# A change to a kernel

A Trainium2 kernel in raw Bass. Each change is traced through the code before it is run; then its result is given, and at the end why.

## The inputs

From the reference program:

~~~python
kernel_name = 'mk_gnn_preln_d4_gnn_r8_7b6047'
~~~

The reference program's inputs, by name, type and shape:

~~~text
x: float32 [6250, 128]
src: int32 [200000]
dst: int32 [200000]
edge_attr_20: float32 [200000, 20]
edge_type_64: int32 [200000]
edge_weight1: float32 [200000, 1]
L0_gnn_W1: float32 [128, 128]
L0_gnn_b1: float32 [128]
L0_gnn_W2: float32 [128, 128]
L0_gnn_b2: float32 [128]
L1_gnn_W_in: float32 [128, 128]
L1_gnn_W_f1: float32 [20, 128]
L1_gnn_b_f1: float32 [128]
L1_gnn_W_f2: float32 [128, 128]
L1_gnn_b_f2: float32 [128]
L1_gnn_W_o1: float32 [128, 128]
L1_gnn_b_o1: float32 [128]
L1_gnn_W_o2: float32 [128, 128]
L1_gnn_b_o2: float32 [128]
L2_gnn_Wl: float32 [128, 128]
L2_gnn_bl: float32 [128]
L2_gnn_Wr: float32 [128, 128]
L2_gnn_br: float32 [128]
L2_gnn_We: float32 [1, 128]
L2_gnn_att: float32 [128]
L2_gnn_bias_out: float32 [128]
L2_gnn_bn_gamma: float32 [128]
L2_gnn_bn_beta: float32 [128]
L3_gnn_rel_embed_weight: float32 [64, 128]
L3_gnn_W: float32 [128, 128]
~~~

## The kernel

This version passes the check below. Parts that the changes do not touch are left out, as marked.

~~~python
from contextlib import ExitStack
import concourse.bass as bass
from concourse import mybir
F32 = mybir.dt.float32
BF16 = mybir.dt.bfloat16
I32 = mybir.dt.int32
ALU = mybir.AluOpType
ACT = mybir.ActivationFunctionType
AX = mybir.AxisListType.X
P = 128
NODES = 6250
D = 128
EDGES = 200000
RBF = 20
NTYPE = 64
LOG2 = 0.6931471805599453
WIN = (NODES + P - 1) // P
WP = WIN + 1
LAST = NODES - (WIN - 1) * P
KG = 4
GE = KG * P
U = 4
NG = (EDGES // GE + 1 + WIN + U - 1) // U * U
T = 10
NCH = (EDGES + GE + P * T - 1) // (P * T)
J = NCH * T
EP = P * J
FULL = EDGES // J
REST = EDGES - FULL * J
RW = 4
C_WT, C_SRC, C_DST, C_TYPE = 0, 1, 2, 3
TURNS = NG // (2 * U)
MW = 132
M_SRC, M_DST, M_TYPE = 128, 129, 130
NOWHERE = WP * P
BIG = 2.0 ** 100
LOW = -(2.0 ** 90)
FAR = float(1 << 22)
# ... lines 39 to 45 stand in the diff
        self.counts = {}
    def __call__(self, sem):
        return self.counts.get(sem.name, 0)
    def cleared(self, sems):
        for sem in sems:
            self.counts[sem.name] = 0
    def passed(self, n, *sems):
        for sem in sems:
            self.counts[sem.name] = self(sem) + n
def program(nc, x, src, dst, attr, etype, weight, W1, b1, W2, b2, W_in, W_f1, b_f1, W_f2, b_f2,
            W_o1, b_o1, W_o2, b_o2, Wl, bl, Wr, br, We, att, bias_out, bn_g, bn_b, rel, WT3, out):
    since = Since()
    top = ExitStack()
    def sb(stack, name, shape, dt=F32):
        return stack.enter_context(nc.sbuf_tensor(name, shape, dt))
    def pb(stack, name, shape, dt=F32):
        return stack.enter_context(nc.psum_tensor(name, shape, dt))
    def sem(name, stack=top):
        return stack.enter_context(nc.semaphore(name))
    def dram(name, shape, dt=F32):
        return nc.dram_tensor(name, shape, dt, kind="Internal").ap()
    with top:
        erec = dram("edge_records", [2 * EP, RW])
        eattr = dram("edge_attributes", [2 * EP, RBF])
        esrc = dram("edge_sources", [2 * EP, 1], I32)
        epos = dram("edge_positions", [2 * EP, 1], I32)
        tpos = dram("target_positions", [EP, 1], I32)
        mrec = dram("message_records", [EP, MW])
        table3 = dram("split_table", [WP * P, 3 * D], BF16)
# ... lines 75 to 80 stand in the diff
        ident = sb(top, "ident", [P, P])
        ident_b = sb(top, "ident_b", [P, P], BF16)
        apart_b = sb(top, "apart_b", [P, P], BF16)
        before = sb(top, "before", [P, P])
        ones = sb(top, "ones", [P, P])
        ones_b = sb(top, "ones_b", [P, P], BF16)
        glist = [sb(top, f"glist{o}", [1, 2, NL], I32) for o in range(2)]
        gbase = [sb(top, f"gbase{o}", [P, NL]) for o in range(2)]
        gsame = [sb(top, f"gsame{o}", [P, NL]) for o in range(2)]
        gfresh = [sb(top, f"gfresh{o}", [P, NL]) for o in range(2)]
        weights = {}
        for name, w in dict(W1=W1, W2=W2, W_in=W_in, W_f2=W_f2, W_o1=W_o1, W_o2=W_o2, Wl=Wl, Wr=Wr,
                            WT3=WT3).items():
            weights[name] = sb(top, "w_" + name, [P, D]), w
        w_f1 = sb(top, "w_f1", [RBF, D])
        rows = {}
        for name, b in dict(b1=b1, b2=b2, b_o1=b_o1, b_o2=b_o2, bl=bl, br=br).items():
            rows[name] = sb(top, "row_" + name, [1, D]), b
        wide = {}
# ... lines 100 to 116 stand in the diff
                for t, w in weights.values():
                    sp.dma_start(t[:, :], w).then_inc(loaded, 16)
                for t, b in rows.values():
                    sp.dma_start(t[:, :], b.rearrange("(a n) -> a n", a=1)).then_inc(loaded, 16)
                for t, b in wide.values():
                    b = b if len(b.shape) == 2 else b.rearrange("(a n) -> a n", a=1)
# ... lines 123 to 143 stand in the diff
                nc.vector.tensor_copy(ident_b[:, :], ident[:, :]).then_inc(cast, 1)
                nc.vector.tensor_scalar(apart_b[:, :], ident[:, :], BIG, -BIG, ALU.mult, ALU.add).then_inc(cast, 1)
# ... lines 146 to 162 stand in the diff
        k.src_win = k.staging[:, :].bitcast(BF16)[:, 0:J]
        k.src_id, k.src_base = k.staging_t[:, 0:NG], k.staging_t[:, NG:2 * NG]
        k.attr_copied = sem("attr_copied")
        pack_edges(k)
        k.xs = sb(top, "xs", [P, WIN, D])
        k.hs = sb(top, "hs", [P, WIN, D])
        k.acc = sb(top, "acc", [P, WP, MW])
        k.near = sb(top, "near", [P, WP, 3 * D], BF16)
        k.stat = [sb(top, f"stat{i}", [P, WIN]) for i in range(2)]
        k.top, k.stored, k.begun, k.loading = top, stored, sem("begun"), sem("loading")
        k.stage = {n: sem(n) for n in (
            "staged", "turned", "turned_sb", "multiplied", "epilogued", "bulk_act", "bulk_pe",
            "rel_ready", "onehot_ready", "onehot_turned", "onehotT_ready", "summed", "added",
            "attr_turned", "attrT_ready", "hidden_ready", "size_ready", "exps_ready", "logs_ready", "positive_ready",
# ... lines 177 to 184 stand in the diff
        publish(k, k.hs, True)
        segment_sums(k, 0)
        node_product(k, "W1", "b1", k.hs, k.hs, "relu", add=k.acc)
        node_product(k, "W2", "b2", k.hs, k.xs, "add")
        layernorm_relu(k)
        node_product(k, "W_in", None, k.hs, k.hs, "copy")
# ... lines 191 to 203 left out
            split_near(k, right)
        clear(k)
        attention(k, 0)
        clear(k)
        gat_output(k)
        layernorm_relu(k)
# ... lines 210 to 216 stand in the diff
class Kit:
    pass
def split3(nc, link, hi, mid, lo, source, rest):
    link(nc.vector.tensor_copy(hi, source))
    link(nc.vector.tensor_tensor(rest, source, hi, ALU.subtract))
    link(nc.vector.tensor_copy(mid, rest))
    link(nc.vector.tensor_tensor(rest, rest, mid, ALU.subtract))
    link(nc.vector.tensor_copy(lo, rest))
def pack_edges(k):
    nc, link, sem, sb = k.nc, k.link, k.sem, k.sb
# ... lines 227 to 268 left out
            def _(pool):
                ri = rec[:, :, :].bitcast(I32)
                for i, col in ((1, C_DST), (0, C_SRC), (2, C_TYPE)):
                    pool.wait_ge(end_in[i], 48)
                    nc.gpsimd.tensor_copy(ri[:, :, col], ends[i][:, :]).then_inc(packed, 1)
                pool.wait_ge(end_in[3], 48)
                nc.gpsimd.tensor_copy(rec[:, :, C_WT], e_wt[:, :]).then_inc(packed, 1)
            @block.scalar
            def _(act):
                act.wait_ge(windowed, 2)
                for w in range(WP + 1):
                    act.wait_ge(signed, w)
                    nc.scalar.activation(seen[1][:, :], win[1][:, :], ACT.Sign, bias=k.half_less[:, w:w + 1],
                                         accum_out=signs[:, w:w + 1]).then_inc(signed, 1)
# ... lines 283 to 328 left out
        past = sb(own, "past", [GP, KG, WIN])
# ... lines 330 to 345 left out
            def _(pool):
                pool.iota(gi_i[:, :], pattern=[[1, KG]], base=0, channel_multiplier=KG).then_inc(numbered, 1)
# ... lines 348 to 398 left out
        part, part_to = sb(own, "part", [P, T, RW]), sb(own, "part_to", [P, T], I32)
# ... lines 400 to 409 left out
            def _(pe):
                nc.tensor.matmul(k.psum[0][:, 0:WP], k.before[:, :], own_count[0][:, :], start=True, stop=True).then_inc(earlier, 1)
# ... lines 412 to 479 left out
            def _(pe):
                nc.tensor.matmul(k.psum[0][:, 0:WP], k.before[:, :], own_count[1][:, :], start=True, stop=True).then_inc(earlier, 1)
            @block.vector
            def _(dve):
                link(dve, nc.vector.memset(k.src_id, -1.0))
                link(dve, nc.vector.memset(k.src_base, 0.0))
                nc.vector.tensor_copy(by_turn(k.src_id), k.iota_f[:, 0:WP])
                dve.wait_ge(earlier, 2)
                link(dve, nc.vector.scalar_tensor_tensor(by_turn(k.src_base), k.psum[0][:, 0:WP], -1.0, first[1][:, :],
                                                         ALU.add, ALU.add))
def load_nodes(k):
    nc, link, xs = k.nc, k.link, k.xs
# ... lines 492 to 496 left out
        def _(dve):
            nc.vector.memset(xs[:, WIN - 1, :], 0.0).then_inc(zeroed, 1)
            dve.wait_ge(x_in, 1)
            link(dve, nc.vector.tensor_copy(k.valid[:, :], valid_i[:, :]))
            link(dve, nc.vector.tensor_scalar(k.valid[:, :], k.valid[:, :], float(LAST), None, ALU.is_lt))
            link(dve, nc.vector.memset(k.near[:, WIN, :], 0.0))
        @block.gpsimd
        def _(pool):
            pool.iota(valid_i[:, :], pattern=[[0, 1]], base=0, channel_multiplier=1).then_inc(x_in, 1)
        @block.sync
        def _(sp):
            sp.wait_ge(zeroed, 1)
            sp.wait_ge(x_in, 1)
            sp.dma_start(xs[:, 0:WIN - 1, :], k.x[0:(WIN - 1) * P, :].rearrange("(w p) d -> p w d", p=P)).then_inc(x_in, 16)
            sp.dma_start(xs[0:LAST, WIN - 1, :], k.x[(WIN - 1) * P:NODES, :]).then_inc(x_in, 16)
            sp.wait_ge(x_in, 33)
def layernorm_relu(k):
    nc, link, xs, hs = k.nc, k.link, k.xs, k.hs
# ... lines 515 to 533 left out
        def _(act):
            act.wait_ge(by_act, b + 1)
            nc.scalar.activation(stat[1][:, :], stat[1][:, :], ACT.Sqrt).then_inc(by_act, 1)
# ... lines 537 to 541 left out
        def _(dve):
            parts = [k.near[:, 0:WIN, i * D:(i + 1) * D] for i in range(3)]
            split3(nc, lambda ins: k.link(dve, ins), *parts, t[:, :, :], k.acc[:, 0:WIN, 0:D])
# ... lines 545 to 562 left out
def node_product(k, W, bias, src, dst, how, add=None):
# ... lines 564 to 613 left out
        def _(act):
            with act.Fori(0, turns) as i:
                act.wait_ge(turned, t + i + 1)
                nc.scalar.activation(k.staging_t[:, :], all_banks[:, 0:n], ACT.Copy).then_inc(turned_sb, 1)
# ... lines 618 to 622 left out
    nc, link, hs = k.nc, k.link, k.hs
# ... lines 624 to 628 left out
        def _(act):
            nc.scalar.activation(soft, hs[:, :, :], ACT.Abs).then_inc(by_act, 1)
            act.wait_ge(by_act, b + 1)
            nc.scalar.activation(soft, soft, ACT.Exp, scale=-1.0).then_inc(by_act, 1)
            act.wait_ge(by_act, b + 2)
            nc.scalar.activation(soft, soft, ACT.Ln, bias=1.0).then_inc(by_act, 1)
        @block.vector
        def _(dve):
            dve.wait_ge(by_act, b + 3)
            link(dve, nc.vector.tensor_scalar(hs[:, :, :], hs[:, :, :], 0.0, -LOG2, ALU.max, ALU.add))
            link(dve, nc.vector.tensor_tensor(hs[:, :, :], hs[:, :, :], soft, ALU.add))
    k.since.passed(3, by_act)
def clear(k):
    sems = [*k.stage.values(), *k.rows_in]
# ... lines 643 to 646 left out
        def _(dve):
            dve.sem_clear(range(nums[0], nums[-1] + 1))
# ... lines 649 to 651 left out
        self.eng, self.kept = eng, {}
    def turn(self):
        self.kept = {}
# ... lines 655 to 662 left out
        self.sems = [k.stage[name] for name in leads]
        self.lead = dict(zip([sem.name for sem in self.sems], leads.values()))
        assert not any(k.since(sem) for sem in self.sems)
        k.since.passed(1, *self.sems)
    def start(self, eng, *sems):
        for sem in sems:
            eng.sem_inc(sem, CREDIT - self.lead[sem.name])
    def wait(self, eng, now, sem, g, a, behind=0):
        eng.wait_ge(sem, now(g, a - behind + 1 + CREDIT - self.lead[sem.name]))
# ... lines 672 to 674 left out
        for lead, stage in stages:
# ... lines 676 to 685 left out
def per_slot(since, sems, each, lead):
    for u, sem in enumerate(sems):
        since.passed(each * in_slot(u, lead), sem)
def window(eng, k, o, g):
    return bass.ds(eng.value_load(k.glist[o][0:1, 0, bass.ds(g, 1)], min_val=0, max_val=WIN), 1)
def first_edge(eng, k, o, g):
    return eng.value_load(k.glist[o][0:1, 1, bass.ds(g, 1)], min_val=0, max_val=EDGES + (EP if o == 0 else 0))
def segment_sums(k, o):
    nc, st = k.nc, k.stage
    rel_ready, onehot_ready, summed, added, kept = (st[x] for x in ("rel_ready", "onehot_ready", "summed", "added", "kept"))
# ... lines 696 to 701 stand in the diff
        rows = k.sb(own, f"sum_rows{o}", [P, U, KG, width])
        rel = k.sb(own, f"sum_rel{o}", [P, U, KG])
# ... lines 704 to 709 stand in the diff
            ranks = k.sb(own, "src_ranks", [P, J])
            pos, pos_i = k.sb(own, "src_pos", [P, J]), k.sb(own, "src_pos_i", [P, J], I32)
            ranked, pos_ready, pos_out = k.sem("src_ranked", own), k.sem("src_pos_ready", own), k.sem("src_pos_out", own)
        with nc.Block() as block:
            @block.sync
            def _(sp):
# ... lines 716 to 726 stand in the diff
                        sp.dma_start(k.epos[half * EP:(half + 1) * EP, :].rearrange("(p j) a -> p (j a)", p=P), pos_i[:, :])\
                            .then_inc(pos_out, 16)
                    sp.wait_ge(pos_out, 32)
            if o == 0:
                @block.gpsimd
                def _(pool):
                    now = Counts(pool)
                    def gather(g, a):
                        u = a % U
                        pool.wait_ge(k.rows_in[u], now(g, s_row[u] + 16 * (a // U + 1), 16 // U))
                        pool.wait_ge(summed, now(g, s_sum + a + 1))
                        pool.sem_inc(k.begun, 1)
                        for q in range(KG):
                            pool.indirect_dma_start(
                                far[:, u, q, :], None, k.table3[:, :],
# ... lines 742 to 749 stand in the diff
                def one_hot(g, a):
# ... lines 751 to 761 stand in the diff
                    dve.wait_ge(summed, now(g, s_sum + U + a + 1))
                    dve.wait_ge(added, now(g, s_add + 2 + a))
                    dve.wait_ge(kept, now(g, s_kept + a + 1))
                    nc.vector.scalar_tensor_tensor(cur[:, u, :], cur[:, (u - 1) % U, :], k.gsame[o][:, bass.ds(g + a, 1)],
                                                   k.psum[a % 2][:, 0:D], ALU.mult, ALU.add).then_inc(added, 1)
                def rank(g, a):
                    w = bass.ds(g, 1)
                    id_col, base_col = k.src_id[:, w], k.src_base[:, w]
                    if a == 0:
                        nc.vector.tensor_scalar(mine[:, :], k.src_win[:, :], id_col, None, ALU.is_equal).then_inc(ranked, 2)
                    elif a == 2:
                        dve.wait_ge(ranked, now(g, 2))
                        nc.vector.tensor_tensor_scan(ranks[:, :], k.ones_b[:, 0:1].to_broadcast([P, J]), mine[:, :], base_col,
                                                     ALU.mult, ALU.add).then_inc(ranked, 2)
# ... lines 776 to 783 left out
                skewed(dve, (HOT, one_hot), (ADD, add), *(((0, lambda g, a: None if isinstance(g, int) else rank(g, a)),) if o == 0 else ()),
                       counts=now, turn=2 * U)
                if o == 0:
                    dve.wait_ge(ranked, NG)
                    nc.vector.tensor_copy(pos_i[:, :], pos[:, :]).then_inc(pos_ready, 1)
            @block.scalar
            def _(act):
                now = Counts(act)
                act.sem_inc(kept, U)
                def keep(g, a):
                    act.wait_ge(added, now(g, s_add + 2 + a + 1))
                    act.sem_inc(k.loading, 1)
                    act.wait_ge(kept, now(g, s_kept + U + a))
# ... lines 797 to 803 stand in the diff
                now = Counts(pe)
                def total(g, a):
                    u = a % U
                    pe.wait_ge(onehot_ready, now(g, s_hot + a + 1))
                    pe.wait_ge(added, now(g, s_add + a + 1))
                    if o == 0:
                        pe.wait_ge(k.pool_done[u], now(g, s_pool[u] + 16 * KG * (a // U + 1), 16 * KG // U))
                    for q in range(KG):
                        for part in range(3 if o == 0 else 1):
                            rhs = far[:, u, q, part * D:(part + 1) * D] if o == 0 else rows[:, u, q, 0:D]
# ... lines 814 to 823 stand in the diff
def filter_messages(k):
    nc, st = k.nc, k.stage
    ATTR, HIDDEN, POSITIVE, HOT, TURN, SOFT, FILTER, MESSAGE = 6, 5, 4, 4, 3, 2, 1, 0
    LOAD, SLOTS = 7, 2 * U
    stages = Stages(k, dict(
        attr_turned=ATTR, attrT_ready=ATTR, hidden_ready=HIDDEN, size_ready=HIDDEN, exps_ready=HIDDEN, logs_ready=HIDDEN,
        positive_ready=POSITIVE, rel_ready=HOT, onehot_ready=HOT, onehot_turned=TURN, onehotT_ready=TURN, soft_ready=SOFT,
        far_ready=FILTER, filter_ready=FILTER, off_ready=MESSAGE, index_ready=MESSAGE, biased=MESSAGE, message_ready=MESSAGE))
    (attr_turned, attrT_ready, hidden_ready, size_ready, exps_ready, logs_ready, positive_ready, rel_ready, onehot_ready,
     onehot_turned, onehotT_ready, soft_ready, far_ready, filter_ready, off_ready, index_ready, biased, message_ready) = \
        stages.sems
    wait, start = stages.wait, stages.start
# ... lines 836 to 839 left out
    with ExitStack() as own:
        sb = lambda name, shape, dt=F32: k.sb(own, name, shape, dt)
        rows, pos = sb("f_rows", [P, SLOTS, KG, RW]), sb("f_pos", [P, SLOTS, KG], I32)
        attr = sb("f_attr", [P, SLOTS, KG, RBF])
        rows_in = [k.sem(f"f_rows_in{u}", own) for u in range(SLOTS)]
        rel, hot = sb("f_rel", [P, SLOTS, KG]), sb("f_hot", [P, U, KG, P], BF16)
        hot_t, attr_t = sb("f_hot_t", [P, U, GE], BF16), sb("f_attr_t", [RBF, 2, GE])
# ... lines 847 to 1001 left out
def near_rows(pe, k, o, g, ps, hot_t, ready, value, stop=True):
# ... lines 1003 to 1006 left out
        for part in range(3):
# ... lines 1008 to 1010 left out
def attention(k, layer):
    nc, st, o = k.nc, k.stage, layer
    HOT, TURN, SCORE, MAX, SUM, ADD = 5, 4, 3, 2, 1, 0
    NEAR = TURN if o == 0 else SCORE
    stages = Stages(k, dict(rel_ready=HOT, kinds_ready=HOT, onehot_ready=HOT, onehot_turned=TURN, onehotT_ready=TURN,
                            edge_term=NEAR, near_ready=NEAR, in1=SCORE, in2=SCORE, in3=SCORE, edge_dot=SCORE, scores=SCORE,
                            spread=MAX, group_max=MAX, exp_in=MAX, weighed=MAX, shrink=MAX, prob_turned=MAX, prob_ready=SUM,
                            summed=SUM, added=ADD))
    (rel_ready, kinds_ready, onehot_ready, onehot_turned, onehotT_ready, edge_term, near_ready, in1, in2, in3, edge_dot,
     scores, spread, group_max, exp_in, weighed, shrink, prob_turned, prob_ready, summed, added) = stages.sems
    wait, start = stages.wait, stages.start
    kept = st["kept"]
    s_pool = k.since(k.pool_done[0])
    assert all(k.since(x) == s_pool for x in k.pool_done) and not any(k.since(x) for x in k.rows_in)
    width, key, other = (RW, C_DST, C_SRC) if o == 0 else (MW, M_SRC, M_DST)
    records = k.erec if o == 0 else k.mrec
    HW = P if o == 0 else P + NTYPE
    We, att = k.wide["We"][0], k.wide["att"][0]
    XW = D + 4
    with ExitStack() as own:
        sb = lambda name, shape, dt=F32: k.sb(own, f"{name}{o}", shape, dt)
        rows, rel, hide = sb("a_rows", [P, U, KG, width]), sb("a_rel", [P, U, KG]), sb("a_hide", [P, U, KG])
        kind = sb("a_kind", [P, U, KG])
        hot, hot_t = sb("a_hot", [P, U, KG, HW], BF16), sb("a_hot_t", [P, U, GE], BF16)
        kind_t = sb("a_kind_t", [NTYPE, 2, GE], BF16) if o else None
        far = sb("a_far", [P, U, KG, XW])
        term = sb("a_term", [P, 2, KG, D])
        work = sb("a_work", [P, KG, D])
        raw, score = sb("a_raw", [P, KG]), sb("a_score", [P, U, KG])
        gmax = sb("a_gmax", [P, 1])
        before, bounded, factor = sb("a_before", [P, U]), sb("a_bounded", [P, U]), sb("a_factor", [P, U])
        cur = sb("a_cur", [P, U, XW])
        prob_t, prob = sb("a_prob_t", [P, 2, GE]), sb("a_prob", [P, 2, GE])
        hot_ps = k.psum[0].bitcast(BF16)
        near_ps, spread_ps, prob_ps, sum_ps = k.psum[1:3], k.psum[3:5], k.psum[5], k.psum[6:8]
        with nc.Block() as block:
# ... lines 1047 to 1050 left out
                def load(g, a):
                    wait(sp, now, scores, g, a, U)
                    e0 = first_edge(sp, k, o, g + a)
                    sp.dma_start(rows[:, a % U, :, :].rearrange("p q c -> p (q c)"),
                                 records[bass.ds(e0, GE), :].rearrange("(p q) c -> p (q c)", q=KG)).then_inc(k.rows_in[a % U], 16)
                def keep(g, a):
                    wait(sp, now, added, g, a)
                    sp.sem_inc(k.loading, 1)
                    sp.wait_ge(kept, now(g, 16 * (U + a), 16))
                    sp.sem_inc(k.loading, 1)
                    w = window(sp, k, o, g + a)
                    sp.dma_start(k.acc[:, w, 0:D + 2], cur[:, a % U, 0:D + 2].unsqueeze(1)).then_inc(kept, 16)
# ... lines 1063 to 1190 left out
            def _(pe):
# ... lines 1192 to 1219 left out
                def rows_near(g, a):
# ... lines 1221 to 1228 left out
                    for q in range(KG):
                        cols = slice(q * P, (q + 1) * P)
# ... lines 1231 to 1233 left out
                        for part in range(3):
                            last = nc.tensor.matmul(near_ps[b][:, cols], kind_t[:, b, cols], k.rel3[:, part * D:(part + 1) * D],
                                                    start=False, stop=part == 2)
                    last.then_inc(near_ready, 1)
                def turn_prob(g, a):
                    b = a % 2
                    wait(pe, now, weighed, g, a)
                    for q in range(KG):
                        last = nc.tensor.transpose(prob_ps[:, q * P:(q + 1) * P], prob_t[:, b, q * P:(q + 1) * P], k.ident[:, :])
                    last.then_inc(prob_turned, 1)
                skewed(pe, (MAX, spreads), *(((SUM, sums), (TURN, turn), (NEAR, rows_near)) if o == 0 else
                                             ((NEAR, rows_near), (SUM, sums), (TURN, turn))),
# ... lines 1246 to 1251 stand in the diff
    b, p = k.since(by_act), k.since(by_pe)
    full = [P, WIN, D]
    spread = lambda t: t.unsqueeze(1).to_broadcast(full)
    with ExitStack() as own:
        part, mean = k.sb(own, "bn_part", [P, D]), k.sb(own, "bn_mean", [P, D])
        scale = k.sb(own, "bn_scale", [P, D])
        with nc.Block() as block:
            @block.vector
            def _(dve):
# ... lines 1261 to 1265 left out
                nc.vector.tensor_tensor(hs[:, :, :], hs[:, :, :], spread(k.wide["bias_out"][0][:, :]), ALU.add).then_inc(by_act, 1)
# ... lines 1267 to 1285 left out
            def _(act):
                act.wait_ge(by_act, b + 1)
                nc.scalar.activation(hs[:, :, :], hs[:, :, :], ACT.Gelu).then_inc(by_act, 1)
                act.wait_ge(by_act, b + 3)
                nc.scalar.activation(scale[:, :], scale[:, :], ACT.Sqrt).then_inc(by_act, 1)
            @block.tensor
            def _(pe):
                for i in range(2):
                    pe.wait_ge(by_pe, p + 2 * i + 1)
                    nc.tensor.matmul(k.psum[0][:, 0:D], k.ones[:, :], part[:, :], start=True, stop=True).then_inc(by_pe, 1)
    k.since.passed(4, by_act, by_pe)
def relation_output(k):
    nc, link, acc, stat = k.nc, k.link, k.acc, k.stat
# ... lines 1299 to 1302 left out
        col, row, top = k.sb(own, "top_col", [P, 1]), k.sb(own, "top_row", [1, 1]), k.sb(own, "top_all", [P, 1])
# ... lines 1304 to 1322 left out
            def _(act):
                act.wait_ge(by_act, b + 1)
                nc.scalar.activation(stat[0][:, :], stat[0][:, :], ACT.Exp).then_inc(by_act, 1)
            @block.tensor
            def _(pe):
                pe.wait_ge(by_pe, p + 1)
                nc.tensor.transpose(k.psum[0][0:1, 0:P], col[:, :], k.ident[:, :]).then_inc(by_pe, 1)
                pe.wait_ge(by_pe, p + 3)
                nc.tensor.matmul(k.psum[1][:, 0:1], k.ones[0:1, :], row[:, :], start=True, stop=True).then_inc(by_pe, 1)
# ... lines 1332 to 1338 left out
        def _(sp):
            sp.dma_start(k.out[0:(WIN - 1) * P, :].rearrange("(w p) d -> p w d", p=P), k.xs[:, 0:WIN - 1, :]).then_inc(out, 16)
            sp.dma_start(k.out[(WIN - 1) * P:NODES, :], k.xs[0:LAST, WIN - 1, :]).then_inc(out, 16)
            sp.wait_ge(out, b + 32)
# ... lines 1343 to 1362 left out
~~~

## The check

Each version is built for the chip and then run in the instruction-level simulator with its race detector on. The run must end, and the outputs must be finite and agree with the reference within bounds. A version can fail by a data race, a semaphore race, a deadlock, NaN or inf, wrong values, a read of memory that it has not written, or a refusal by the build. The simulator fills memory that was never written with NaN and refuses most reads of bytes that still belong to an earlier tile.

## Change 1, to the kernel above

~~~diff
--- before.py
+++ after.py
@@ -39,7 +39,9 @@
 NL = NG + 5 * U
 ATTR_PARTS = [slice(i * EDGES // 8, (i + 1) * EDGES // 8) for i in range(8)]
 LOADS = 6
-CREDIT = 10
+CREDIT = 16
+COLS, COL_DST, COL_HIDE, COL_REL, COL_KIND = 16, 0, 4, 8, 12
+NS = NG + 4 * U
 GP = NL // KG
 class Since:
     def __init__(self):
@@ -75,6 +77,8 @@
         table = dram("node_table", [WP * P, D])
         lists = dram("group_lists", [2, 2, NL], I32)
         bases = dram("group_bases", [2, NL])
+        skeys = dram("source_keys", [NS, 2 * GE], BF16)
+        scols = dram("source_columns", [NS * P, COLS])
         iota_b = sb(top, "iota_b", [P, P], BF16)
         iota_i = sb(top, "iota_i", [P, P], I32)
         iota_f, half_less = sb(top, "iota_f", [P, P]), sb(top, "half_less", [P, WP + 1])
@@ -100,17 +104,19 @@
         for name, b in dict(b_f2=b_f2, We=We, att=att, bias_out=bias_out, bn_g=bn_g, bn_b=bn_b).items():
             wide[name] = sb(top, "wide_" + name, [P, D]), b
         bf1 = sb(top, "bf1", [P, 1])
-        rel_f = sb(top, "rel_f", [NTYPE, D])
-        rel3 = sb(top, "rel3", [NTYPE, 3 * D], BF16)
+        rel_f = sb(top, "rel_f", [P, D])
+        rel2 = sb(top, "rel2", [P, 2 * D], BF16)
+        part_id, part_i = sb(top, "part_id", [P, 2]), sb(top, "part_i", [P, 1], I32)
         staging, staging_t = sb(top, "staging", [P, TILES * D]), sb(top, "staging_t", [P, TILES * D])
-        relr = staging[0:NTYPE, 0:D]
+        relr = staging[:, 0:D]
+        rel_hi, rel_mid, rel_lo = (staging_t[:, i * D:(i + 1) * D].bitcast(BF16)[:, 0:D] for i in range(3))
         loaded, made, cast, chain, stored = (sem(n) for n in ("loaded", "made", "cast", "chain", "stored"))
         linked = [0]
         def link(eng, ins):
             linked[0] += 1
             ins.then_inc(chain, 1)
             eng.wait_ge(chain, linked[0])
-        n_loads = len(weights) + len(rows) + len(wide) + 3
+        n_loads = len(weights) + len(rows) + len(wide) + 4
         with nc.Block() as block:
             @block.sync
             def _(sp):
@@ -123,21 +129,23 @@
                     sp.dma_start(t[:, :], b.broadcast_to([P, D])).then_inc(loaded, 16)
                 sp.dma_start(w_f1[:, :], W_f1).then_inc(loaded, 16)
                 sp.dma_start(bf1[:, :], b_f1.rearrange("(n a) -> n a", a=1)).then_inc(loaded, 16)
-                sp.dma_start(rel_f[:, :], rel).then_inc(loaded, 16)
+                for half in range(2):
+                    sp.dma_start(rel_f[half * NTYPE:(half + 1) * NTYPE, :], rel).then_inc(loaded, 16)
                 sp.wait_ge(loaded, 16 * n_loads)
             @block.gpsimd
             def _(pool):
                 pool.iota(iota_i[:, :], pattern=[[1, P]], base=0, channel_multiplier=0).then_inc(made, 1)
+                pool.iota(part_i[:, :], pattern=[[0, 1]], base=0, channel_multiplier=1).then_inc(made, 1)
                 pool.memset(ident[:, :], 0.0).then_inc(made, 1)
                 pool.memset(before[:, :], 1.0).then_inc(made, 1)
-                pool.wait_ge(made, 3)
+                pool.wait_ge(made, 4)
                 pool.affine_select(out=ident[:, :], in_=ident[:, :], compare_op=ALU.not_equal, fill=1.0,
                                    base=0, pattern=[[-1, P]], channel_multiplier=1).then_inc(made, 1)
                 pool.affine_select(out=before[:, :], in_=before[:, :], compare_op=ALU.is_ge, fill=0.0,
                                    base=-1, pattern=[[1, P]], channel_multiplier=-1).then_inc(made, 1)
             @block.vector
             def _(dve):
-                dve.wait_ge(made, 5)
+                dve.wait_ge(made, 6)
                 nc.vector.tensor_copy(iota_b[:, :], iota_i[:, :]).then_inc(cast, 1)
                 link(dve, nc.vector.tensor_copy(iota_f[:, :], iota_i[:, :]))
                 nc.vector.tensor_scalar(half_less[:, :], iota_f[:, 0:WP + 1], -1.0, 0.5, ALU.mult, ALU.add).then_inc(cast, 1)
@@ -146,17 +154,22 @@
                 nc.vector.memset(ones[:, :], 1.0).then_inc(cast, 1)
                 nc.vector.memset(ones_b[:, :], 1.0).then_inc(cast, 1)
                 dve.wait_ge(loaded, 16 * n_loads)
-                split3(nc, lambda ins: link(dve, ins), rel3[:, 0:D], rel3[:, D:2 * D], rel3[:, 2 * D:3 * D],
-                       rel_f[:, :], relr)
+                split3(nc, lambda ins: link(dve, ins), rel_hi, rel_mid, rel_lo, rel_f[:, :], relr)
+                nc.vector.tensor_copy(rel2[0:NTYPE, 0:D], rel_hi[0:NTYPE, :])
+                nc.vector.tensor_copy(rel2[NTYPE:P, 0:D], rel_mid[NTYPE:P, :])
+                nc.vector.tensor_copy(rel2[0:NTYPE, D:2 * D], rel_lo[0:NTYPE, :])
+                nc.vector.tensor_copy(part_id[:, 0:1], part_i[:, :])
+                link(dve, nc.vector.tensor_scalar(part_i[:, :], part_i[:, :], NTYPE - 1, None, ALU.bitwise_and))
+                link(dve, nc.vector.tensor_copy(part_id[:, 1:2], part_i[:, :]))
         k = Kit()
         k.nc, k.since, k.link, k.chain, k.linked, k.sem, k.sb, k.pb = nc, since, link, chain, linked, sem, sb, pb
         k.x, k.out = x, out
         k.src, k.dst, k.attr, k.etype, k.weight = src, dst, attr, etype, weight
-        k.erec, k.eattr, k.esrc, k.epos, k.tpos, k.mrec, k.table3, k.table, k.lists, k.bases = erec, eattr, esrc, epos, tpos, mrec, table3, table, lists, bases
+        k.erec, k.eattr, k.esrc, k.epos, k.tpos, k.mrec, k.table3, k.table, k.lists, k.bases, k.skeys, k.scols = erec, eattr, esrc, epos, tpos, mrec, table3, table, lists, bases, skeys, scols
         k.iota_b, k.iota_f, k.half_less, k.ident, k.ident_b, k.apart_b = iota_b, iota_f, half_less, ident, ident_b, apart_b
         k.before, k.ones, k.ones_b, k.glist, k.gbase = before, ones, ones_b, glist, gbase
         k.gsame, k.gfresh = gsame, gfresh
-        k.weights, k.rows, k.wide, k.w_f1, k.bf1, k.rel3 = weights, rows, wide, w_f1, bf1, rel3
+        k.weights, k.rows, k.wide, k.w_f1, k.bf1, k.rel2, k.part_id = weights, rows, wide, w_f1, bf1, rel2, part_id
         k.banks = pb(top, "banks", [P, 8, 512])
         k.psum = [k.banks[:, i, :] for i in range(8)]
         k.staging, k.staging_t = staging, staging_t
@@ -177,8 +190,10 @@
             "soft_ready", "off_ready",
             "filter_ready", "far_ready", "biased", "message_ready", "index_ready",
             "edge_term", "near_ready", "in1", "in2", "in3", "edge_dot", "scores", "spread", "group_max", "kinds_ready", "kept",
+            "keys_taken", "masked", "noted", "hidden", "keys_turned", "keys_ready", "keys_out",
             "exp_in", "weighed", "shrink", "prob_turned", "prob_ready")}
         k.rows_in = [sem(f"rows_in{u}") for u in range(U)]
+        k.loads_in, k.gathered = ([sem(f"{n}{u}") for u in range(2 * U)] for n in ("loads_in", "gathered"))
         k.pool_done = [sem(f"pool_done{u}") for u in range(U)]
         load_nodes(k)
         layernorm_relu(k)
@@ -210,7 +225,7 @@
         publish(k, k.hs, False)
         split_near(k, k.hs)
         clear(k)
-        attention(k, 1)
+        relation(k)
         relation_output(k)
         node_product(k, "WT3", None, k.hs, k.xs, "leaky")
         store_nodes(k)
@@ -696,6 +711,7 @@
     width, key = (RW, C_DST) if o == 0 else (MW, M_SRC)
     records = k.erec if o == 0 else k.mrec
     s_rel, s_hot, s_sum, s_add, s_kept = (k.since(x) for x in (rel_ready, onehot_ready, summed, added, kept))
+    s_stored = k.since(k.stored)
     s_row, s_pool = [k.since(x) for x in k.rows_in], [k.since(x) for x in k.pool_done]
     LOAD, HOT, SUM, ADD = 1, 1, 0, 0
     with ExitStack() as own:
@@ -704,6 +720,11 @@
         hot = k.sb(own, f"sum_hot{o}", [P, U, KG, P], BF16 if o == 0 else F32)
         far = k.sb(own, "sum_far", [P, U, KG, 3 * D], BF16) if o == 0 else None
         cur = k.sb(own, f"sum_cur{o}", [P, U, D])
+        noted, hidden, keys_turned, keys_ready, keys_out = (st[x] for x in ("noted", "hidden", "keys_turned", "keys_ready", "keys_out"))
+        if o:
+            scol, skey = k.sb(own, "sum_cols", [P, U, COLS]), k.sb(own, "sum_keys", [2 * KG, U, P], BF16)
+            none = k.sb(own, "sum_none", [P, COLS])
+            assert not any(k.since(x) for x in (noted, hidden, keys_turned, keys_ready, keys_out))
         if o == 0:
             mine = k.sb(own, "src_mine", [P, J], BF16)
             chosen = k.sb(own, "src_chosen", [P, J])
@@ -716,11 +737,27 @@
                 now = Counts(sp)
                 def load(g, a):
                     sp.wait_ge(summed, now(g, s_sum + a + 1))
+                    if o:
+                        sp.wait_ge(noted, now(g, a + 1))
                     e0 = first_edge(sp, k, o, g + a)
                     sp.dma_start(rows[:, a % U, :, :].rearrange("p q c -> p (q c)"),
                                  records[bass.ds(e0, GE), :].rearrange("(p q) c -> p (q c)", q=KG))\
                         .then_inc(k.rows_in[a % U], 16)
-                skewed(sp, (LOAD, load), counts=now, turn=2 * U)
+                def store(g, a):
+                    u, n = a % U, g + a
+                    sp.wait_ge(keys_ready, now(g, 2 + a + 1))
+                    sp.dma_start(k.scols[bass.ds(n * P, P), :], scol[:, u, :]).then_inc(keys_out, 16)
+                    sp.dma_start(k.skeys[bass.ds(n, 1), :].rearrange("a (r e) -> (a r) e", e=P), skey[:, u, :]).then_inc(keys_out, 16)
+                if o:
+                    sp.sem_inc(keys_out, 32 * U)
+                    sp.wait_ge(hidden, 1)
+                    for n in range(NG, NS):
+                        sp.dma_start(k.scols[n * P:(n + 1) * P, :], none[:, :]).then_inc(k.stored, 16)
+                        sp.dma_start(k.skeys[n, :].rearrange("(p q) -> p q", p=P), none[:, 0:KG].bitcast(BF16)).then_inc(k.stored, 16)
+                    sp.wait_ge(k.stored, s_stored + 32 * (NS - NG))
+                skewed(sp, (LOAD, load), *(((SUM, store),) if o else ()), counts=now, turn=2 * U)
+                if o:
+                    sp.wait_ge(keys_out, 32 * (NG + U))
                 if o == 0:
                     sp.wait_ge(pos_ready, 1)
                     for half in range(2):
@@ -742,8 +779,25 @@
                                 bass.IndirectOffsetOnAxis(ap=rows[:, u, q, C_SRC:C_SRC + 1].bitcast(I32), axis=0))\
                                 .then_inc(k.pool_done[u], 16)
                     skewed(pool, (SUM, gather), counts=now, turn=2 * U)
+            else:
+                @block.gpsimd
+                def _(pool):
+                    now = Counts(pool)
+                    pool.sem_inc(noted, U)
+                    def note(g, a):
+                        u = a % U
+                        pool.wait_ge(k.rows_in[u], now(g, s_row[u] + 16 * (a // U + 1), 16 // U))
+                        pool.wait_ge(keys_out, now(g, 32 * (a + 1), 32))
+                        nc.gpsimd.tensor_copy(scol[:, u, COL_DST:COL_DST + KG].bitcast(I32), rows[:, u, :, M_DST].bitcast(I32))
+                        nc.gpsimd.tensor_copy(scol[:, u, COL_KIND:COL_KIND + KG], rows[:, u, :, M_TYPE].bitcast(I32)).then_inc(noted, 1)
+                        pool.wait_ge(rel_ready, now(g, s_rel + a + 1))
+                        nc.gpsimd.tensor_scalar(scol[:, u, COL_HIDE:COL_HIDE + KG], scol[:, u, COL_REL:COL_REL + KG], float(P), -BIG,
+                                                ALU.is_ge, ALU.mult).then_inc(hidden, 1)
+                    skewed(pool, (SUM, note), counts=now, turn=2 * U)
             @block.vector
             def _(dve):
+                if o:
+                    nc.vector.memset(none[:, :], 0.0).then_inc(hidden, 1)
                 nc.vector.memset(cur[:, :, :], 0.0)
                 nc.vector.memset(k.acc[:, :, :], 0.0).then_inc(added, 2)
                 now = Counts(dve)
@@ -751,11 +805,14 @@
                     u = a % U
                     dve.wait_ge(k.rows_in[u], now(g, s_row[u] + 16 * (a // U + 1), 16 // U))
                     dve.wait_ge(summed, now(g, s_sum + a + 1))
-                    nc.vector.tensor_scalar(rel[:, u, :], rows[:, u, :, key].bitcast(I32), k.gbase[o][:, bass.ds(g + a, 1)],
+                    if o:
+                        dve.wait_ge(keys_out, now(g, 32 * (a + 1), 32))
+                    near = scol[:, u, COL_REL:COL_REL + KG] if o else rel[:, u, :]
+                    nc.vector.tensor_scalar(near, rows[:, u, :, key].bitcast(I32), k.gbase[o][:, bass.ds(g + a, 1)],
                                             None, ALU.subtract).then_inc(rel_ready, 1)
                     dve.wait_ge(rel_ready, now(g, s_rel + a + 1))
                     for q in range(KG):
-                        last = nc.vector.tensor_scalar(hot[:, u, q, :], k.iota_b[:, :], rel[:, u, q:q + 1], None, ALU.is_equal)
+                        last = nc.vector.tensor_scalar(hot[:, u, q, :], k.iota_b[:, :], near[:, q:q + 1], None, ALU.is_equal)
                     last.then_inc(onehot_ready, 1)
                 def add(g, a):
                     u = a % U
@@ -797,7 +854,14 @@
                     act.sem_inc(k.loading, 1)
                     w = window(act, k, o, g + a)
                     nc.scalar.activation(k.acc[:, w, 0:D], cur[:, a % U, :].unsqueeze(1), ACT.Copy).then_inc(kept, 1)
-                skewed(act, (ADD, keep), counts=now, turn=2 * U)
+                if o:
+                    act.sem_inc(keys_ready, 2)
+                def take_keys(g, a):
+                    u = a % U
+                    act.wait_ge(keys_turned, now(g, a + 1))
+                    act.wait_ge(keys_out, now(g, 32 * (a + 1), 32))
+                    nc.scalar.activation(skey[:, u, :], k.psum[2 + a % 2][0:2 * KG, 0:P], ACT.Copy).then_inc(keys_ready, 1)
+                skewed(act, (ADD, keep), *(((SUM, take_keys),) if o else ()), counts=now, turn=2 * U)
             @block.tensor
             def _(pe):
                 pe.sem_inc(summed, U)
@@ -814,10 +878,23 @@
                             last = nc.tensor.matmul(k.psum[a % 2][:, 0:D], hot[:, u, q, :], rhs,
                                                     start=q == 0 and part == 0, stop=q == KG - 1 and part == (2 if o == 0 else 0))
                     last.then_inc(summed, 1)
+                    if o:
+                        pe.wait_ge(noted, now(g, U + a + 1))
+                        pe.wait_ge(hidden, now(g, 1 + a + 1))
+                        pe.wait_ge(keys_ready, now(g, a + 1))
+                        nc.tensor.transpose(k.psum[2 + a % 2][0:2 * KG, 0:P], scol[:, u, COL_REL:COL_REL + 2 * KG], k.ident[:, :])\
+                            .then_inc(keys_turned, 1)
                 skewed(pe, (SUM, total), counts=now, turn=2 * U)
     k.since.passed(NG + HOT, rel_ready, onehot_ready)
     k.since.passed(NG + U, summed, kept)
     k.since.passed(NG + 2, added)
+    if o:
+        k.since.passed(NG + U, noted)
+        k.since.passed(NG + 1, hidden)
+        k.since.passed(NG, keys_turned)
+        k.since.passed(NG + 2, keys_ready)
+        k.since.passed(32 * (NG + U), keys_out)
+        k.since.passed(32 * (NS - NG), k.stored)
     per_slot(k.since, k.rows_in, 16, LOAD)
     if o == 0:
         per_slot(k.since, k.pool_done, 16 * KG, 0)
@@ -1246,6 +1323,179 @@
                        (MAX, turn_prob), counts=now, turn=2 * U)
     per_slot(k.since, k.rows_in, 16, LOADS)
     per_slot(k.since, k.pool_done, 16 * KG, TURN)
+def relation(k):
+    nc, o = k.nc, 1
+    LOAD, GATHER, HOT, NEAR, SCORE, MAX, WEIGH, ADD = 7, 6, 5, 4, 3, 2, 1, 0
+    S, H = 2 * U, 4
+    stages = Stages(k, dict(keys_taken=HOT, onehotT_ready=HOT, near_ready=NEAR, edge_term=NEAR, edge_dot=SCORE, masked=SCORE, scores=SCORE,
+                            spread=MAX, group_max=MAX, exp_in=MAX, weighed=MAX, shrink=MAX, prob_ready=WEIGH, summed=WEIGH,
+                            added=ADD))
+    (keys_taken, onehotT_ready, near_ready, edge_term, edge_dot, masked, scores, spread, group_max, exp_in, weighed, shrink, prob_ready,
+     summed, added) = stages.sems
+    wait, start = stages.wait, stages.start
+    kept = k.stage["kept"]
+    XW = D + 4
+    with ExitStack() as own:
+        sb = lambda name, shape, dt=F32: k.sb(own, "r_" + name, shape, dt)
+        keys, cols = sb("keys", [P, H, 2 * GE], BF16), sb("cols", [P, S, COLS])
+        hot_t, kind_t = sb("hot_t", [P, H, GE], BF16), sb("kind_t", [P, H, GE], BF16)
+        far = sb("far", [P, S, KG, XW])
+        work, raw, score, peak = sb("work", [P, KG, D]), sb("raw", [P, KG]), sb("score", [P, S, KG]), sb("peak", [P, S])
+        gmax, before, factor = sb("gmax", [P, 1]), sb("before", [P, S]), sb("factor", [P, S])
+        prob, share = sb("prob", [P, S, KG]), sb("share", [P, 2, KG, P])
+        cur = sb("cur", [P, S, XW])
+        loads_in, gathered = k.loads_in, k.gathered
+        near_ps, sum_ps, peak_ps = k.psum[0:4], k.psum[4:6], k.psum[6:8]
+        def slot_count(now, g, a, each, n):
+            return now(g, each * (a // n + 1), each // n)
+        with nc.Block() as block:
+            @block.sync
+            def _(sp):
+                now = Counts(sp)
+                sp.sem_inc(kept, 16 * S)
+                def load(g, a):
+                    wait(sp, now, keys_taken, g, a, H)
+                    wait(sp, now, prob_ready, g, a, S)
+                    n = g + a
+                    sp.dma_start(keys[:, a % H, :], k.skeys[bass.ds(n, 1), :].broadcast_to([P, 2 * GE])).then_inc(loads_in[a % S], 16)
+                    sp.dma_start(cols[:, a % S, :], k.scols[bass.ds(n * P, P), :]).then_inc(loads_in[a % S], 16)
+                def keep(g, a):
+                    wait(sp, now, added, g, a)
+                    sp.sem_inc(k.loading, 1)
+                    sp.wait_ge(kept, now(g, 16 * (S + a), 16))
+                    sp.sem_inc(k.loading, 1)
+                    w = window(sp, k, o, g + a)
+                    sp.dma_start(k.acc[:, w, 0:D + 2], cur[:, a % S, 0:D + 2].unsqueeze(1)).then_inc(kept, 16)
+                skewed(sp, (LOAD, load), (ADD, keep), counts=now, turn=S)
+                for u in range(S):
+                    sp.wait_ge(loads_in[u], len(range(u, NG + LOAD, S)) * 32)
+                sp.wait_ge(kept, 16 * (S + NG))
+            @block.gpsimd
+            def _(pool):
+                now = Counts(pool)
+                def gather(g, a):
+                    u = a % S
+                    pool.wait_ge(loads_in[u], slot_count(now, g, a, 32, S))
+                    wait(pool, now, summed, g, a, S)
+                    pool.sem_inc(k.begun, 1)
+                    for q in range(KG):
+                        pool.indirect_dma_start(
+                            far[:, u, q, 0:D], None, k.table[:, :],
+                            bass.IndirectOffsetOnAxis(ap=cols[:, u, COL_DST + q:COL_DST + q + 1].bitcast(I32), axis=0))\
+                            .then_inc(gathered[u], 16)
+                skewed(pool, (GATHER, gather), counts=now, turn=S)
+            @block.vector
+            def _(dve):
+                now = Counts(dve)
+                k.link(dve, nc.vector.memset(k.acc[:, :, :], 0.0))
+                k.link(dve, nc.vector.memset(k.acc[:, :, D + 1:D + 2], -LOW))
+                k.link(dve, nc.vector.memset(cur[:, :, :], 0.0))
+                k.link(dve, nc.vector.memset(cur[:, :, D + 1:D + 2], -LOW))
+                k.link(dve, nc.vector.memset(far[:, :, :, :], 1.0))
+                start(dve, keys_taken, onehotT_ready, edge_dot, masked, scores, group_max, exp_in, prob_ready, added)
+                def one_hots(g, a):
+                    h = a % H
+                    dve.wait_ge(loads_in[a % S], slot_count(now, g, a, 32, S))
+                    wait(dve, now, near_ready, g, a, H)
+                    nc.vector.tensor_scalar(hot_t[:, h, :], keys[:, h, 0:GE], k.part_id[:, 0:1], None, ALU.is_equal)
+                    nc.vector.tensor_scalar(kind_t[:, h, :], keys[:, h, GE:], k.part_id[:, 1:2], None, ALU.is_equal)\
+                        .then_inc(onehotT_ready, 1)
+                    wait(dve, now, onehotT_ready, g, a)
+                    dve.sem_inc(keys_taken, 1)
+                def score_edges(g, a):
+                    u, b = a % S, a % H
+                    dve.wait_ge(gathered[u], slot_count(now, g, a, 16 * KG, S))
+                    wait(dve, now, edge_term, g, a)
+                    wait(dve, now, scores, g, a, 1)
+                    for q in range(KG):
+                        last = nc.vector.scalar_tensor_tensor(
+                            work[:, q, :], near_ps[b][:, q * D:(q + 1) * D], 1.0, far[:, u, q, 0:D], ALU.mult, ALU.mult,
+                            accum_out=raw[:, q:q + 1])
+                    last.then_inc(edge_dot, 1)
+                    wait(dve, now, edge_dot, g, a)
+                    wait(dve, now, weighed, g, a, S)
+                    nc.vector.tensor_tensor(score[:, u, :], raw[:, :], cols[:, u, COL_HIDE:COL_HIDE + KG], ALU.add).then_inc(masked, 1)
+                    wait(dve, now, masked, g, a)
+                    wait(dve, now, spread, g, a, S)
+                    nc.vector.tensor_reduce(peak[:, u:u + 1], score[:, u, :], AX, ALU.max).then_inc(scores, 1)
+                def running_max(g, a):
+                    u, f = a % S, bass.ds(g + a, 1)
+                    past = cur[:, (u - 1) % S, D + 1:D + 2]
+                    wait(dve, now, exp_in, g, a, 1)
+                    wait(dve, now, shrink, g, a, S)
+                    nc.vector.tensor_scalar(before[:, u:u + 1], past, k.gfresh[o][:, f], None, ALU.add)
+                    wait(dve, now, spread, g, a)
+                    nc.vector.tensor_reduce(gmax[:, :], peak_ps[a % 2][:, 0:P], AX, ALU.max).then_inc(group_max, 1)
+                    dve.wait_ge(kept, now(g, 16 * (a + 1), 16))
+                    wait(dve, now, group_max, g, a)
+                    nc.vector.scalar_tensor_tensor(cur[:, u, D + 1:D + 2], gmax[:, :], -1.0, past, ALU.mult, ALU.min)\
+                        .then_inc(exp_in, 1)
+                def weigh(g, a):
+                    u, b = a % S, a % 2
+                    wait(dve, now, weighed, g, a)
+                    wait(dve, now, summed, g, a, 2)
+                    for q in range(KG):
+                        last = nc.vector.tensor_scalar(share[:, b, q, :], k.iota_b[:, :], cols[:, u, COL_REL + q:COL_REL + q + 1],
+                                                       prob[:, u, q:q + 1], ALU.is_equal, ALU.mult)
+                    last.then_inc(prob_ready, 1)
+                def add(g, a):
+                    u, b = a % S, a % 2
+                    wait(dve, now, summed, g, a)
+                    wait(dve, now, shrink, g, a)
+                    wait(dve, now, added, g, a, 1)
+                    nc.vector.scalar_tensor_tensor(cur[:, u, 0:D + 1], cur[:, (u - 1) % S, 0:D + 1], factor[:, u:u + 1],
+                                                   sum_ps[b][:, 0:D + 1], ALU.mult, ALU.add).then_inc(added, 1)
+                skewed(dve, (MAX, running_max), (WEIGH, weigh), (HOT, one_hots), (ADD, add), (SCORE, score_edges), counts=now, turn=S)
+            @block.scalar
+            def _(act):
+                now = Counts(act)
+                start(act, edge_term, weighed, shrink)
+                def terms(g, a):
+                    b = a % H
+                    wait(act, now, near_ready, g, a)
+                    nc.scalar.activation(near_ps[b], near_ps[b], ACT.Tanh).then_inc(edge_term, 1)
+                def exps(g, a):
+                    u = a % S
+                    wait(act, now, exp_in, g, a)
+                    wait(act, now, prob_ready, g, a, S)
+                    nc.scalar.activation(prob[:, u, :], score[:, u, :], ACT.Exp, bias=cur[:, u, D + 1:D + 2]).then_inc(weighed, 1)
+                    wait(act, now, added, g, a, S)
+                    nc.scalar.activation(factor[:, u:u + 1], before[:, u:u + 1], ACT.Exp, scale=-1.0,
+                                         bias=cur[:, u, D + 1:D + 2]).then_inc(shrink, 1)
+                skewed(act, (MAX, exps), (NEAR, terms), counts=now, turn=S)
+            @block.tensor
+            def _(pe):
+                now = Counts(pe)
+                start(pe, near_ready, spread, summed)
+                def near(g, a):
+                    h, b = a % H, a % H
+                    w = window(pe, k, o, g + a)
+                    wait(pe, now, onehotT_ready, g, a)
+                    wait(pe, now, scores, g, a, H)
+                    for q in range(KG):
+                        span = slice(q * P, (q + 1) * P)
+                        for part in range(3):
+                            nc.tensor.matmul(near_ps[b][:, span], hot_t[:, h, span], k.near[:, w, part * D:(part + 1) * D]
+                                             .rearrange("p a d -> p (a d)"), start=part == 0, stop=False)
+                        nc.tensor.matmul(near_ps[b][:, span], kind_t[:, h, span], k.rel2[:, 0:D], start=False, stop=False)
+                        last = nc.tensor.matmul(near_ps[b][:, span], kind_t[0:NTYPE, h, span], k.rel2[0:NTYPE, D:2 * D],
+                                                start=False, stop=True)
+                    last.then_inc(near_ready, 1)
+                def spreads(g, a):
+                    u = a % S
+                    wait(pe, now, scores, g, a)
+                    wait(pe, now, group_max, g, a, 2)
+                    nc.tensor.matmul(peak_ps[a % 2][:, 0:P], peak[:, u:u + 1].to_broadcast([P, P]), k.ident[:, :],
+                                     start=True, stop=True).then_inc(spread, 1)
+                def sums(g, a):
+                    u, b = a % S, a % 2
+                    wait(pe, now, prob_ready, g, a)
+                    wait(pe, now, added, g, a, 2)
+                    for q in range(KG):
+                        last = nc.tensor.matmul(sum_ps[b][:, 0:D + 1], share[:, b, q, :], far[:, u, q, 0:D + 1],
+                                                start=q == 0, stop=q == KG - 1)
+                    last.then_inc(summed, 1)
+                skewed(pe, (MAX, spreads), (WEIGH, sums), (NEAR, near), counts=now, turn=S)
 def gat_output(k):
     nc, link, hs, acc, stat = k.nc, k.link, k.hs, k.acc, k.stat
     by_act, by_pe = k.stage["bulk_act"], k.stage["bulk_pe"]
~~~

### Trace

1. The hunks in order.
   - Constants: `CREDIT` goes 10→16; `COLS`, the column offsets and `NS = NG + 4*U` are new.
   - DRAM `skeys` and `scols` are new.
   - Setup: `rel_f` grows to 128 rows; `rel2`, `part_id`, `part_i` are new; `made` waits become 4 and 6; `n_loads` ends in 4.
   - Seven stage semaphores are added, and eight each of `loads_in` and `gathered`.
   - `attention(k, 1)` becomes `relation(k)`.
   - `segment_sums` with `o == 1` gains `scol`, `skey`, `none`, a Pool block, a store on SP, a copy on ScalarE, a transpose on PE into banks 2 and 3, and `keys_out`.
   - `relation` is new: eight slots, near banks 0-3, sum banks 4-5, peak banks 6-7.

2. Setup. Do the counts of `made` match? Two iotas and two memsets give 4, two selects give 6. The loads are the dictionaries plus `w_f1`, `bf1` and two halves of `rel_f`, hence 4. `rel2` is filled in rows 0-63 of both halves and rows 64-127 of columns 0:D. The unfilled corner is never read, since `relation` takes `rel2[:, 0:D]` and `rel2[0:NTYPE, D:2*D]`. The last three copies into `rel2` are followed by linked instructions in the same block, and the reader is many blocks later.

3. Key layout. `scol` columns 8-15 hold REL and KIND. Transposed, they give 8 rows of 128 in bank 2 + a%2. `skeys` row n is 8*128 = 1024 = 2*GE, so `keys[:, h, 0:GE]` is q*128+p of REL and the rest is KIND. Bf16 is exact for 0..127, and larger values cannot round into that range. `hot_t` compares with p and `kind_t` with p & 63, matching the high/middle stacking of `rel2`. The layout agrees.

4. Rows beyond NG. `LOAD = 7` reaches row NG+6; `NS` is NG+16. SP writes rows NG..NG+15 from `none`, after `hidden >= 1`. Could another increment meet that wait? Pool's first increment needs `rows_in`, which SP loads only after this wait, so only the memset can. The closing `k.stored` wait asks for the full total. Those rows are defined.

5. `CREDIT`. The smallest wait in `relation` has lead 7 and behind 8: 0-8+1+16-7 = 2, positive. Semaphores begin at `CREDIT - lead`, so index a needs a+1 increments and the first `behind` trips pass. `HOT` waits on `near_ready` four behind, matching `H = 4`. Consistent.

6. Slots in `relation`. Two DMAs of 16 feed `loads_in[u]`, and readers wait 32 per use. The next load of a slot waits on `prob_ready` eight behind, and that weighing follows the gathers and scores of the old index. Thus one use of a slot's semaphore is in flight at a time. `gathered[u]` receives 4*16 = 64 and is awaited in full. `kept` starts at 128, and SP waits 16*(8+a) before issuing store a, so one store is in flight. These are sound.

7. `relation` PSUM and space. `near` waits four behind on `scores` before rewriting a bank; Tanh follows `near_ready`, and VectorE follows `edge_term`. Each q group starts after the previous group closed, so clearing the bank's bits harms no open sum. Sum and peak banks wait two behind. The two largest new tiles are `far` at 16,896 bytes per partition and `keys` at 8,192, in place of `a_rows`, `a_far`, `a_prob` and `a_prob_t`, which together take about 25 KB; growth is small.

8. `segment_sums` operands. Pool reads and writes SBUF only. The PE transpose writes fp32 in banks 2-3 at partition 0, and ScalarE reads eight partitions. PE waits `keys_ready >= n+1`, which with the initial 2 means copy n-2 is done: two banks, closed. PE also waits `noted` at U+n+1 and `hidden` at n+2, covering Pool's columns, and `onehot_ready` covers REL.

9. Reuse of `scol` and `skey`. The store is
   `sp.dma_start(k.scols[...], scol[:, u, :]).then_inc(keys_out, 16)`
   followed by a `skeys` store also adding 16. `keys_out` begins at 32*U = 128. VectorE, Pool and ScalarE each wait `now(g, 32 * (a + 1), 32)` before writing slot u.
   At n = 0..3 the waits are 32..128, met by the credit. At n = 4 the wait is 160, meant to say both DMAs of store 0 have landed, freeing slot 0. At n = 8 it is 288, meant for stores 0 to 4. At n = NG-1 it is 32*NG, meant for stores through NG-5.

10. Question: can other increments reach 160 while store 0 is unfinished? Before store n, SP waits only `keys_ready >= 2+n+1`. It does not wait on `keys_out` inside the loop; the wait for 32*(NG+U) stands after it. Store 1 needs ScalarE's copy 1, whose `keys_out` wait is 64, already met by the credit. Stores 2 and 3 likewise need 96 and 128. So stores 0 to 2, six DMAs, can all be outstanding on one semaphore when VectorE waits for 160.

11. Does the SP queue order their completions? The Trainium skill's DMA page says completion is not FIFO per issuing engine, and that two DMAs in flight sharing one semaphore can let an intermediate wait pass early; it asks for one semaphore per in-flight slot. Part of store 1's increments may fill the count to 160 while store 0's `skeys` part still reads `skey[:, 0, :]`. Or they may do so with `scol[:, 0, :]` still being read.

12. Does another edge close it? `keys_ready` certifies that ScalarE filled `skey`, not that a store has landed. `noted`, `hidden` and `summed` certify compute. The load's wait on `noted` depends on Pool's `keys_out` wait, the same ambiguous count. No other printed wait tests a particular store's landing. The surrounding code avoids this pattern: `rows_in` is per slot, and `kept` in `relation` is serialized.

13. Weighing. Layouts, tail rows, credits and PSUM reuse close. `keys_out` does not: from n = 4 each intermediate threshold can be met by increments of a later store. The ambiguous wait itself is the first defect, with a possible overwrite under a reading DMA as its consequence. The forecast is a semaphore race in `segment_sums(k, 1)`; the remaining doubt is whether the detector credits same-queue DMAs with an order.

Verdict before the run: it fails with a semaphore race (chance of passing: 21 in 100).

### Result

The version failed with a semaphore race.

~~~text
SemaphoreRace: Pool (I-5079) waits for semaphore $180 keys_out >= 160, which can be met by SP (I-4754) (incremented it to 160) and also by SP (I-4830) (incremented it to 224): on hardware the wait may pass after either.
~~~

## Trying a fix

Steps 9 to 12 found this fault. Pool's `keys_out >= 160` guards slot 0 in `note`; SP reaches 160 at I-4754, but I-4830, reaching 224, is also unordered with the wait. A repair must order store n after store n-1's landing; one SP wait serves the Pool, VectorE and ScalarE waits together.

~~~diff
--- before.py
+++ after.py
@@ -747,4 +747,5 @@
                     u, n = a % U, g + a
                     sp.wait_ge(keys_ready, now(g, 2 + a + 1))
+                    sp.wait_ge(keys_out, now(g, 32 * (U + a), 32))
                     sp.dma_start(k.scols[bass.ds(n * P, P), :], scol[:, u, :]).then_inc(keys_out, 16)
                     sp.dma_start(k.skeys[bass.ds(n, 1), :].rearrange("a (r e) -> (a r) e", e=P), skey[:, u, :]).then_inc(keys_out, 16)
~~~

Before store n SP now requires 128 + 32n, which is the credit plus both DMAs of every earlier store, so increments of a later store are ordered after those that any reader counts. Store 0 passes on the credit, and each later wait needs only DMAs already issued, so no cycle appears. No total or space changes. The remaining risk is a second fault in `relation`, which the failed run may not have reached. Chance of passing: 77 in 100.

The patched version passed the check.

The pass confirms that the race on `keys_out` is gone and that `relation` hid no second fault that the check finds; the patched version was not run on a chip. The wait cures the fault but adds more order than needed. It gives up the overlap of stores: SP now holds each store, and the loads behind it, until the previous store has landed. The try says that a repair must order store n after the landing of store n-1; that is not so. With one `keys_out` semaphore per slot, awaited for both DMAs of the slot's last store, each wait would also name its store, because the next store from that slot comes only after the Pool, VectorE and ScalarE waits for the slot.

## Why change 1 failed

The Trainium skill's DMA page supplies the rule: completion is not FIFO per issuing engine, and DMAs in flight that share a semaphore can fill an earlier one's count. An increment of such a DMA that a wait did not count is safe only when ordered after the wait or after the increments it counted. Before the change nothing protected these lines: the stores and their semaphore are new.

By that page a chip could be harmed: Pool, VectorE or ScalarE could overwrite a slot that a store still reads, leaving wrong keys in DRAM. That was not run.

The trace in hindsight. The forecast was right. Steps 10 and 11 decided it.

Step 5 is false: "The smallest wait in `relation` has lead 7 and behind 8: 0-8+1+16-7 = 2". No semaphore in its `Stages` has lead 7; the largest is 5, with behind 4. The smallest printed wait is lead 2, behind 8 (`spread`, `weighed`, `shrink`): 0-8+1+16-2 = 7. It stays positive, so the step's conclusion stands.

The bodies of `skewed` and `Stages` are partly left out, so trip order in steps 5 and 6 rests partly on unseen lines. The result settles step 13's doubt: for this wait the detector gives the increments of these same-queue DMAs no order. The patched version supplies that order with a wait on SP.

To carry over. When a change adds DMA stores whose buffers are reused by slot, check each wait for an intermediate total for increments that it does not count. If one of them is ordered neither after the wait nor after the increments that the wait counts, the wait does not prove that the intended store has landed. Several DMAs in flight on one semaphore are safe when the wait counts them all, as it does the two DMAs of one store in the patched version.
